# A change to a kernel

A Trainium2 kernel in Tile. Each change is traced through the code before it is run; then its result is given, and at the end why.

## The inputs

From the reference program:

~~~python
kernel_name = 'mk_cond_resid_d1_seqx_r4_d36b50'
def setup_inputs(seed: int=0):
    np.random.seed(seed)
    _w = jnp.asarray
    def _rec_inputs():
        import jax
        import jax.numpy as jnp
        _rk = jax.random.key(seed)
        x = -0.0005207 + 1.001 * jax.random.normal(jax.random.fold_in(_rk, 1), (8, 512, 256), jnp.float32)
        _lenS = 512 - jax.random.randint(jax.random.fold_in(_rk, 7), (8,), 0, max(1, 512 // 4) + 1, jnp.int32)
        _lenS2 = 512 - jax.random.randint(jax.random.fold_in(_rk, 8), (8,), 0, max(1, 512 // 4) + 1, jnp.int32)
        fside_Bx8_0 = jax.random.uniform(jax.random.fold_in(_rk, 11), (8, 8), jnp.float32, 0.0, 0.556406)
        condB_sharedgateprob = jax.random.uniform(jax.random.fold_in(_rk, 12), (8,), jnp.float32, 0.0, 0.794948)
        return (x, fside_Bx8_0, condB_sharedgateprob)
    x, fside_Bx8_0, condB_sharedgateprob = _rec_inputs()
    def _L0_cond_setup():
        import jax, jax.numpy as jnp
        import numpy as np
        E, B, S, D, F = (8, 2, 256, 256, 1024)
        key = jax.random.key(seed)
        ks = jax.random.split(key, 9)
        sc_d = 1.0 / np.sqrt(D)
        sc_f = 1.0 / np.sqrt(F)
        hidden_states = jax.random.normal(ks[0], (B, S, D), dtype=jnp.float32)
        gating_probs = jax.nn.softmax(jax.random.normal(ks[1], (B, E), dtype=jnp.float32), axis=-1)
        shared_gate_prob = jax.nn.sigmoid(jax.random.normal(ks[2], (B, 1), dtype=jnp.float32))
        Wg = jax.random.normal(ks[3], (E, D, F), dtype=jnp.float32) * sc_d
        Wu = jax.random.normal(ks[4], (E, D, F), dtype=jnp.float32) * sc_d
        Wd = jax.random.normal(ks[5], (E, F, D), dtype=jnp.float32) * sc_f
        Sg = jax.random.normal(ks[6], (D, F), dtype=jnp.float32) * sc_d
        Su = jax.random.normal(ks[7], (D, F), dtype=jnp.float32) * sc_d
        Sd = jax.random.normal(ks[8], (F, D), dtype=jnp.float32) * sc_f
        return {'hidden_states': hidden_states, 'gating_probs': gating_probs, 'shared_gate_prob': shared_gate_prob, 'Wg': Wg, 'Wu': Wu, 'Wd': Wd, 'Sg': Sg, 'Su': Su, 'Sd': Sd}
    _L0_cond_all = _L0_cond_setup()
    _L0_cond_in = {k: v for k, v in _L0_cond_all.items() if k in ('Wg', 'Wu', 'Wd', 'Sg', 'Su', 'Sd')}
    del _L0_cond_all
    return {'x': x, 'fside_Bx8_0': fside_Bx8_0, 'condB_sharedgateprob': condB_sharedgateprob, 'L0_cond_Wg': _L0_cond_in['Wg'], 'L0_cond_Wu': _L0_cond_in['Wu'], 'L0_cond_Wd': _L0_cond_in['Wd'], 'L0_cond_Sg': _L0_cond_in['Sg'], 'L0_cond_Su': _L0_cond_in['Su'], 'L0_cond_Sd': _L0_cond_in['Sd']}
~~~

## The kernel

This version passes the check below.

~~~python
from contextlib import ExitStack
import concourse.bass as bass
import concourse.tile as tile
from concourse import mybir
from concourse.bass import ts
from concourse.masks import make_identity
from concourse._compat import with_exitstack
F32 = mybir.dt.float32
AF = mybir.ActivationFunctionType
ALU = mybir.AluOpType
PSUM = bass.MemoryType.PSUM
@with_exitstack
def kernel_body(
    ctx: ExitStack,
    tc: tile.TileContext,
    x: bass.AP,
    gates: bass.AP,
    shared_gate: bass.AP,
    Wg: bass.AP,
    Wu: bass.AP,
    Wd: bass.AP,
    Sg: bass.AP,
    Su: bass.AP,
    Sd: bass.AP,
    out: bass.AP,
):
    nc = tc.nc
    B, S, D = x.shape
    E, _, F = Wg.shape
    P = 128
    NT = S // P
    NE = E + 1
    NI = 4
    GRP = F // (NI * P)
    NH = B // NI
    CI = (0.0, 1.0, -1.0, 2.0)
    PAIRS = ((1, 0), (0, 2), (3, 0), (1, 2), (3, 1), (3, 2))
    OWN = (0, 1, 2, 3, 4, 5)
    const = ctx.enter_context(tc.tile_pool(name="const", bufs=1))
    wpool = ctx.enter_context(tc.tile_pool(name="w", bufs=5))
    atpool = ctx.enter_context(tc.tile_pool(name="at", bufs=3))
    upool = ctx.enter_context(tc.tile_pool(name="u", bufs=3))
    xpool = ctx.enter_context(tc.tile_pool(name="xp", bufs=4))
    vpool = ctx.enter_context(tc.tile_pool(name="v", bufs=3))
    bpool = ctx.enter_context(tc.tile_pool(name="b", bufs=2))
    ppool = ctx.enter_context(tc.tile_pool(name="p", bufs=6))
    ddpool = ctx.enter_context(tc.tile_pool(name="dd", bufs=8))
    hpool = ctx.enter_context(tc.tile_pool(name="h", bufs=12))
    sumpool = ctx.enter_context(tc.tile_pool(name="sum", bufs=8))
    tpool = ctx.enter_context(tc.tile_pool(name="t", bufs=2))
    apool = ctx.enter_context(tc.tile_pool(name="ap", bufs=1))
    zpool = ctx.enter_context(tc.tile_pool(name="z", bufs=6))
    spool = ctx.enter_context(tc.tile_pool(name="s", bufs=4))
    dpool = ctx.enter_context(tc.tile_pool(name="d", bufs=2))
    iopool = ctx.enter_context(tc.tile_pool(name="io", bufs=2))
    dram = ctx.enter_context(
        tc.tile_pool(name="dram", bufs=1, space=bass.MemoryType.DRAM)
    )
    ps_g = ctx.enter_context(tc.tile_pool(name="ps_g", bufs=3, space=PSUM))
    ps_o = ctx.enter_context(tc.tile_pool(name="ps_o", bufs=1, space=PSUM))
    ident = const.tile([P, P], F32, name="ident")
    make_identity(nc, ident)
    gp = nc.gpsimd
    ve = nc.vector
    def weights(e):
        return (Wg[e], Wu[e], Wd[e]) if e < E else (Sg, Su, Sd)
    coef = const.tile([P, NE, B], F32, name="coef")
    gt = const.tile([P, B, E], F32, name="gt")
    sgt = const.tile([P, B], F32, name="sgt")
    def load_gates():
        nc.scalar.dma_start(
            gt.rearrange("p b e -> p (b e)"),
            gates.rearrange("b e -> (b e)").partition_broadcast(P),
        )
        nc.scalar.dma_start(sgt, shared_gate.partition_broadcast(P))
    def make_coef():
        rest = const.tile([P, B], F32, name="rest")
        gp.tensor_scalar(rest, sgt, -1.0, 1.0, ALU.mult, ALU.add)
        for e in range(E):
            gp.tensor_tensor(coef[:, e, :], gt[:, :, e], rest, ALU.mult)
        gp.tensor_copy(coef[:, E, :], sgt)
    scratch = {}
    back = {}
    made = []
    xhub = {}
    turned = [False, False]
    po_next = [0]
    held = [False, False]
    def new_po(name, turns=False):
        k = po_next[0]
        if held[k]:
            k = 1 - k
        if not turns:
            po_next[0] = 1 - k
        return ps_o.tile([P, S], F32, tag=f"po{k}", name=name), k
    def turn(bank, blocks):
        for t, block in enumerate(blocks):
            nc.tensor.transpose(bank[:, ts(t, P)], block, ident)
    def load_rows(pool, tag, b):
        rows = []
        for c in range(2):
            t = pool.tile([P, 2, D], F32, tag=tag, name=f"xin{b}_{c}")
            nc.sync.dma_start(
                t, x[b].rearrange("(p t) d -> p t d", t=NT)[:, 2 * c : 2 * c + 2, :]
            )
            rows.append(t)
        return rows
    def turn_x(h, pool, tag, loaded=None):
        rows = loaded or [load_rows(pool, tag, NI * h)]
        for i in range(NI):
            xt = xpool.tile([P, 2, S], F32, tag="x", name=f"x{h}_{i}")
            for n_, k in enumerate((0, 1) if CI[i] == 0.0 else (1, 0)):
                pt, n = new_po(f"ptx{h}_{i}_{k}", h > 0)
                turn(pt, [rows[i][t // 2][:, t % 2, ts(k, P)] for t in range(NT)])
                turned[n] = True
                if k == 1:
                    nc.scalar.copy(xt[:, 1], pt)
                elif CI[i] == 0.0:
                    ve.tensor_copy(xt[:, 0], pt)
                else:
                    ve.scalar_tensor_tensor(
                        xt[:, 0], xt[:, 1], -CI[i], pt, ALU.mult, ALU.add
                    )
                if n_ == 1:
                    xhub[h, i] = xt
                    if len(rows) < NI:
                        rows.append(load_rows(pool, tag, NI * h + i + 1))
                yield
    def add_scaled(eng, out_, v, d, B):
        if d == 1.0:
            eng.tensor_tensor(out_, v, B, ALU.add)
        else:
            ve.scalar_tensor_tensor(out_, B, d, v, ALU.mult, ALU.add)
    def make_forms(h, p):
        i, j = PAIRS[p]
        d = CI[i] - CI[j]
        v, b0, b1 = (
            zpool.tile([P, S], F32, tag="z", name=f"f{k}{h}_{p}") for k in range(3)
        )
        ve.tensor_sub(v, xhub[h, i][:, 0], xhub[h, j][:, 0])
        add_scaled(ve, b0, v, d, xhub[h, j][:, 1])
        add_scaled(gp, b1, v, d, xhub[h, i][:, 1])
        made.append((h, p, (v, b0, b1)))
    def store_made():
        for h, p, tiles in made:
            scratch[h, p] = dram.tile([P, 3, S], F32, tag=f"xs{h}_{p}", name=f"xs{h}_{p}")
            for k, t in enumerate(tiles):
                nc.sync.dma_start(scratch[h, p][:, k], t)
        made.clear()
    def x_difference(u, p):
        i, j = PAIRS[p]
        v = vpool.tile([P, S], F32, tag="v", name=f"v{u.name}_{p}")
        if (u.h, p) not in scratch:
            ve.tensor_sub(v, xhub[u.h, i][:, 0], xhub[u.h, j][:, 0])
        else:
            nc.sync.dma_start(v, scratch[u.h, p][:, 0])
        u.V[p] = v
    def x_sums(u, p):
        i, j = PAIRS[p]
        d = CI[i] - CI[j]
        v = u.V[p]
        b = bpool.tile([P, 2, S], F32, tag="b", name=f"b{u.name}_{p}")
        if (u.h, p) not in scratch:
            add_scaled(ve, b[:, 0], v, d, xhub[u.h, j][:, 1])
            add_scaled(gp, b[:, 1], v, d, xhub[u.h, i][:, 1])
            scratch[u.h, p] = dram.tile(
                [P, 3, S], F32, tag=f"xs{u.h}_{p}", name=f"xs{u.h}_{p}"
            )
            u.store.append((scratch[u.h, p], v, b))
        else:
            nc.sync.dma_start(b, scratch[u.h, p][:, 1:3])
        u.VB[p] = b
    def store_forms(u):
        for to, v, b in u.store:
            nc.sync.dma_start(to[:, 0], v)
            nc.sync.dma_start(to[:, 1:3], b)
        u.store = []
    def touch_banks():
        banks = [
            pool.tile([P, S], F32, tag=tag, name=f"touch{tag}{k}")
            for pool, tag, n in ((ps_g, "g0", 3), (ps_g, "g1", 3), (ps_o, "po0", 1), (ps_o, "po1", 1))
            for k in range(n)
        ]
        zero = zpool.tile([P, 2 * S], mybir.dt.bfloat16, tag="z", name="zero")[:, :S]
        ve.memset(zero, 0.0)
        warm = const.tile([P, 1], F32, name="warm")
        nc.scalar.activation(warm, ident[:, 0:1], AF.Silu)
        for bank in banks:
            nc.tensor.matmul(bank, zero[:, 0:P], zero, start=True, stop=True)
    class Unit:
        pass
    units = []
    for h in range(NH):
        for e in range(NE):
            for g in range(GRP):
                u = Unit()
                u.n, u.h, u.e, u.g = len(units), h, e, g
                u.opens = e == 0 and g == 0
                u.closes = e == NE - 1 and g == GRP - 1
                u.name = f"{h}_{e}_{g}"
                u.raw, u.at, u.U, u.W, u.V, u.VB = {}, {}, {}, {}, {}, {}
                u.Ps, u.Ds, u.f, u.bank, u.h_ = {}, {}, {}, {}, {}
                u.sg, u.rows, u.cols, u.X, u.store = {}, {}, {}, {}, []
                u.sums = []
                u.ad, u.Ud, u.Wd = {}, {}, {}
                units.append(u)
    def load_w(u, i):
        t = wpool.tile([P, 2, 2, P], F32, tag="w", name=f"w{u.name}_{i}")
        for m in range(2):
            nc.sync.dma_start(
                t[:, m],
                weights(u.e)[m][:, ts(NI * u.g + i, P)].rearrange(
                    "(k p) f -> p k f", p=P
                ),
            )
        u.raw[i] = t
    def make_at(u, i):
        raw = u.raw[i]
        if CI[i] == 0.0:
            u.at[i] = raw[:, :, 1]
            return
        t = atpool.tile([P, 2, P], F32, tag="at", name=f"at{u.name}_{i}")
        at_of(t, CI[i], raw[:, :, 0], raw[:, :, 1])
        u.at[i] = t
    def at_of(t, c, a, A):
        if c == -1.0:
            gp.tensor_tensor(t, A, a, ALU.subtract)
        else:
            gp.tensor_tensor(t, a, A, ALU.add)
            if c == 2.0:
                gp.tensor_tensor(t, t, a, ALU.add)
    def difference(U, p, at):
        i, j = PAIRS[p]
        d = CI[i] - CI[j]
        gp.tensor_tensor(U, at[i], at[j], ALU.subtract)
        if d != 1.0:
            nc.scalar.mul(U, U, 1.0 / d)
    def w_difference(u, p):
        U = upool.tile([P, 2, P], F32, tag="u", name=f"u{u.name}_{p}")
        difference(U, p, u.at)
        u.U[p] = U
    def w_sums(u, p):
        i, j = PAIRS[p]
        W = bpool.tile([P, 2, 2, P], F32, tag="wb", name=f"wb{u.name}_{p}")
        gp.tensor_tensor(W[:, 0], u.U[p], u.raw[i][:, :, 0], ALU.subtract)
        gp.tensor_tensor(W[:, 1], u.raw[j][:, :, 0], u.U[p], ALU.subtract)
        u.W[p] = W
    def load_d(u):
        t = dpool.tile([P, NI, D], F32, tag="wd", name=f"wd{u.name}")
        r0 = NI * u.g * P
        nc.sync.dma_start(
            t, weights(u.e)[2][r0 : r0 + NI * P].rearrange("(c p) d -> p c d", p=P)
        )
        u.raw_d = t
    def make_ad(u):
        t = dpool.tile([P, NI, P], F32, tag="ad", name=f"ad{u.name}")
        for i in range(NI):
            a, A = u.raw_d[:, i, 0:P], u.raw_d[:, i, P : 2 * P]
            if CI[i] != 0.0:
                at_of(t[:, i], CI[i], a, A)
                A = t[:, i]
            u.ad[i] = A
    def d_forms(u, p):
        lo, hi = sorted(PAIRS[p])
        U = upool.tile([P, P], F32, tag="ud", name=f"ud{u.name}_{p}")
        difference(U, p, u.ad)
        W = upool.tile([P, 2, P], F32, tag="wd", name=f"wd{u.name}_{p}")
        gp.tensor_tensor(
            W, U.unsqueeze(1).to_broadcast([P, 2, P]),
            u.raw_d[:, lo : hi + 1 : hi - lo, 0:P], ALU.subtract,
        )
        u.Ud[p] = U
        u.Wd[p] = {lo: W[:, 0], hi: W[:, 1]}
    def new_bank(u, m, name):
        return ps_g.tile([P, S], F32, tag=f"g{m}", name=f"{name}{m}_{u.name}")
    def finish(u, m, i, j, bank):
        if m == 0:
            s = spool.tile([P, S], F32, tag="sg", name=f"sg{i}{j}_{u.name}")
            nc.scalar.activation(s, bank, AF.Silu)
            u.sg[i, j] = s
        else:
            b = NI * u.h + j
            t = hpool.tile([P, S], F32, tag="h", name=f"h{i}{j}_{u.name}")
            ve.scalar_tensor_tensor(
                t, u.sg[i, j], coef[:, u.e, b : b + 1], bank, ALU.mult, ALU.mult
            )
            u.h_[i, j] = t
    def P_step(u, i, m):
        bank = new_bank(u, m, f"c{i}{i}")
        u.bank[i, i, m] = bank
        nc.tensor.matmul(
            bank, u.raw[i][:, m, 0], xhub[u.h, i][:, 0], start=True, stop=True
        )
        if i < 3:
            t = ppool.tile([P, S], F32, tag="p", name=f"P{i}{m}_{u.name}")
            nc.scalar.copy(t, bank)
            u.Ps[i, m] = t
        for p, (k, j) in enumerate(PAIRS):
            if max(k, j) == i:
                o = u.Ps[min(k, j), m]
                t = o
                if i < 3:
                    t = zpool.tile([P, S], F32, tag="z", name=f"f{k}{j}{m}_{u.name}")
                if k == i:
                    ve.tensor_sub(t, o, bank)
                else:
                    ve.tensor_sub(t, bank, o)
                u.f[p, m] = t
    def Q_step(u, i, m):
        bank = u.bank[i, i, m]
        nc.tensor.matmul(
            bank, u.at[i][:, m], xhub[u.h, i][:, 1],
            start=False, stop=True, skip_group_check=True,
        )
        finish(u, m, i, i, bank)
        t = ddpool.tile([P, S], F32, tag="dd", name=f"D{i}{m}_{u.name}")
        nc.scalar.copy(t, bank)
        u.Ds[i, m] = t
    def seed(u, p):
        i, j = PAIRS[p]
        for m in range(2):
            u.bank[j, i, m] = new_bank(u, m, f"c{j}{i}")
            nc.scalar.copy(u.bank[j, i, m], u.f[p, m])
    def R1_step(u, p, m):
        i, j = PAIRS[p]
        bank = u.bank[j, i, m]
        nc.tensor.matmul(
            bank, u.U[p][:, m], u.V[p], start=False, stop=True, skip_group_check=True
        )
        other = new_bank(u, m, f"c{i}{j}")
        u.bank[i, j, m] = other
        ve.tensor_sub(other, u.Ds[j, m], bank)
    def R_step(u, p, m, r):
        i, j = PAIRS[p] if r == 0 else PAIRS[p][::-1]
        bank = u.bank[i, j, m]
        nc.tensor.matmul(
            bank, u.W[p][:, r, m], u.VB[p][:, r],
            start=False, stop=True, skip_group_check=True,
        )
        if r == 1:
            ve.tensor_add(bank, bank, u.Ds[j, m])
        finish(u, m, i, j, bank)
    def h_sums(u, p):
        i, j = PAIRS[p]
        u.X[p] = tpool.tile([P, S], F32, tag="t", name=f"X{p}_{u.name}")
        ve.tensor_sub(u.X[p], u.h_[j, i], u.h_[i, j])
        for k, l in ((i, j), (j, i)):
            for which, n in (("rows", k), ("cols", l)):
                u.sums.append((which, n, (k, l)))
    def add_sum(u):
        which, n, at = u.sums.pop(0)
        sums = getattr(u, which)
        first = n not in sums
        if first:
            sums[n] = sumpool.tile([P, S], F32, tag="sum", name=f"{which}{n}_{u.name}")
        gp.tensor_tensor(sums[n], u.h_[n, n] if first else sums[n], u.h_[at], ALU.add)
    def flush_sums(u, which, n):
        while any(w == which and k == n for w, k, _ in u.sums):
            add_sum(u)
    combos = []
    def down(u, acc):
        def tile_of(key):
            acc[key] = apool.tile(
                [P, S], F32, tag=f"acc{key[0]}{key[1]}", name=f"acc{key[0]}{key[1]}_{u.h}"
            )
            return acc[key]
        def put(key, bank, s):
            if key not in acc:
                if s == 1.0:
                    nc.scalar.copy(tile_of(key), bank)
                else:
                    nc.scalar.mul(tile_of(key), bank, s)
            elif s == 1.0:
                ve.tensor_add(acc[key], bank, acc[key])
            elif s == -1.0:
                ve.tensor_sub(acc[key], acc[key], bank)
            else:
                ve.scalar_tensor_tensor(acc[key], bank, s, acc[key], ALU.mult, ALU.add)
        def carried(key, w, b):
            po, k = new_po(f"{key[0]}{key[1]}_{u.name}")
            seeded = key in acc and not turned[k]
            turned[k] = False
            if seeded:
                nc.scalar.copy(po, acc[key])
            nc.tensor.matmul(
                po, w, b, start=not seeded, stop=True, skip_group_check=seeded
            )
            if seeded:
                nc.scalar.copy(acc[key], po)
            else:
                put(key, po, 1.0)
        def single(key, w, b):
            po, k = new_po(f"{key[0]}{key[1]}_{u.name}")
            turned[k] = False
            nc.tensor.matmul(po, w, b, start=True, stop=True)
            return po, k
        def pair(p):
            i, j = PAIRS[p]
            d = CI[i] - CI[j]
            A, k = single(("r", p), u.Wd[p][i], u.h_[i, j])
            put(("B", j), A, d)
            held[k] = True
            yield
            if p in OWN:
                carried(("S", p), u.Wd[p][j], u.h_[j, i])
            else:
                o, _ = single(("s", p), u.Wd[p][j], u.h_[j, i])
                put(("B", i), o, -d)
                put(("V", p), o, -1.0)
            yield
            nc.tensor.matmul(
                A, u.Ud[p], u.X[p], start=False, stop=True, skip_group_check=True
            )
            put(("V", p), A, 1.0)
            held[k] = False
            po_next[0] = 1 - k
            if u.closes:
                V, b = acc["V", p], (acc["b", i], acc["b", j])
                if p in OWN:
                    combos.append((V, -1.0, acc["S", p]))
                    combos.append((acc["B", i], -d, acc["S", p]))
                combos.append((b[0], 1.0, V))
                combos.append((b[1], -1.0, V))
            yield
        def ends_of(i):
            if CI[i] != 0.0:
                combos.append((acc["B", i], -CI[i], acc["b", i]))
            combos.append((u.h, i, acc))
        for p in range(5):
            yield from pair(p)
        for what in ("p0", "q0", "p1", "q1", 5, "q2", "p2", "q3", "p3"):
            if what == 5:
                yield from pair(5)
                continue
            i = int(what[1])
            if what[0] == "p":
                flush_sums(u, "rows", i)
                carried(("b", i), u.raw_d[:, i, 0:P], u.rows[i])
            else:
                flush_sums(u, "cols", i)
                po, _ = single(("q", i), u.ad[i], u.cols[i])
                put(("B", i), po, 1.0)
            if u.closes and what in ("q0", "q1", "p2", "p3"):
                ends_of(i)
            yield
    def combine():
        to, s, what = combos.pop(0)
        if not isinstance(s, float):
            h, i, acc = to, s, what
            for r in (0, 1):
                ends[h, i, r] = acc["bB"[r], i]
        elif s in (1.0, -1.0):
            ve.tensor_tensor(to, to, what, ALU.add if s > 0 else ALU.subtract)
        else:
            ve.scalar_tensor_tensor(to, what, s, to, ALU.mult, ALU.add)
    BACK = [(0, 1), (0, 0), (1, 1), (2, 1), (1, 0), (2, 0), (3, 1), (3, 0)]
    def block_of(a, b, r):
        return a[b].rearrange("(p t) d -> p t d", t=NT)[:, :, ts(r, P)]
    def load_back(h, i, r, pool=None, tag="io"):
        if (h, i, r) not in back:
            xr = (pool or iopool).tile([P, NT, P], F32, tag=tag, name=f"xr{h}_{i}_{r}")
            nc.sync.dma_start(xr, block_of(x, NI * h + i, r))
            back[h, i, r] = xr
        return back[h, i, r]
    def turn_back(h, i, r):
        b = NI * h + i
        block = ends.pop((h, i, r))
        xr = load_back(h, i, r)
        if h + 1 < NH:
            pt, n = new_po(f"pto{b}_{r}", True)
            turned[n] = True
        else:
            pt = ps_g.tile([P, S], F32, tag=f"g{r}", name=f"pto{b}_{r}")
        turn(pt, [block[:, ts(t, P)] for t in range(NT)])
        if h + 1 < NH:
            t = iopool.tile([P, S], F32, tag="to", name=f"to{b}_{r}", bufs=1)
            nc.scalar.copy(t, pt)
            gp.tensor_tensor(xr, t.rearrange("p (t d) -> p t d", t=NT), xr, ALU.add)
        else:
            ve.tensor_add(xr, pt.rearrange("p (t d) -> p t d", t=NT), xr)
        nc.sync.dma_start(block_of(out, b, r), xr)
        n = BACK.index((i, r)) + 1
        if h + 1 < NH and n < len(BACK):
            load_back(h, *BACK[n])
    def gate_up(u, nxt):
        def differences(p):
            x_difference(u, p)
            w_difference(u, p)
        def sums(p):
            x_sums(u, p)
            w_sums(u, p)
        for p, make in ((0, w_difference), (0, w_sums), (1, w_difference), (1, w_sums)):
            make(u, p)
        if u.n:
            make_at(u, 3)
        w_difference(u, 2)
        ahead = ((0, x_difference), (0, x_sums), (1, x_difference), (1, x_sums), (2, x_difference))
        if u.n:
            for p, make in ahead:
                make(u, p)
        for kind, i in (
            ("Q", 0), ("P", 1), ("P", 2), ("Q", 1), ("Q", 2), ("P", 3), ("R", 0), ("Q", 3),
        ):
            if kind == "P" and i == 3:
                seed(u, 0)
            for m in range(2):
                if kind == "Q":
                    Q_step(u, i, m)
                elif kind == "P":
                    P_step(u, i, m)
                    if u.n == 0 and m == 1 and i in (1, 3):
                        for p, make in ahead[:2] if i == 1 else ahead[2:]:
                            make(u, p)
                    if m == 1 and i == 3:
                        make_ad(u)
                else:
                    R1_step(u, 0, m)
                yield
        for p in range(len(PAIRS)):
            last = p + 1 == len(PAIRS)
            if p + 3 < len(PAIRS):
                differences(p + 3)
            d_forms(u, p)
            if nxt is not None:
                if p >= 2:
                    load_w(nxt, p - 2)
                    if p < 5:
                        make_at(nxt, p - 2)
            store_forms(u)
            if p == 5:
                store_made()
            if not last:
                seed(u, p + 1)
            for m in range(2):
                if not last:
                    R1_step(u, p + 1, m)
                elif nxt is not None:
                    P_step(nxt, 0, m)
                yield
                for r in range(2):
                    R_step(u, p, m, r)
                    if m == 1 and r == 1:
                        h_sums(u, p)
                        if p + 2 < len(PAIRS):
                            sums(p + 2)
                    yield
    HUB = "GGD" * 8
    BLOCK = "GGDGGDGGD"
    ORDER = HUB + BLOCK * 6
    FIRST = "TGGTGGTGG" + "G" * 16 + BLOCK * 5
    TAKE = 22
    ends = {}
    since_close = 1000
    BACK_AT = (5, 7, 9, 13, 15, 18, 21, 24)
    HAND = {mybir.EngineType.PE, mybir.EngineType.Pool}
    by_hand = ExitStack()
    by_hand.enter_context(
        tc.manual_schedule(engines=HAND | {mybir.EngineType.Activation})
    )
    load_gates()
    touch_banks()
    loaded = []
    for i in range(NI):
        loaded.append(load_rows(hpool, "h", i))
        load_w(units[0], i)
    turning = turn_x(0, hpool, "h", loaded)
    for _ in range(2):
        next(turning)
    for m in range(2):
        P_step(units[0], 0, m)
    make_coef()
    for i in range(NI):
        make_at(units[0], i)
    behind, acc = iter(()), {}
    for u in units:
        final = u.closes
        if u.opens and u.h:
            since_close = 0
        nxt = units[u.n + 1] if u.n + 1 < len(units) else None
        g = gate_up(u, nxt)
        nG = 0
        for what in ORDER if u.n else FIRST:
            if what == "G":
                if nG == 2:
                    load_d(u)
                if nG == TAKE:
                    for _ in behind:
                        pass
                    if u.opens:
                        acc = {}
                    behind = down(u, acc)
                if final and nxt is not None:
                    if nG == 18:
                        turning = turn_x(u.h + 1, iopool, "io")
                    if nG >= 18 and nG % 3 == 0:
                        next(turning, None)
                    if nG in (33, 39, 45):
                        make_forms(u.h + 1, (nG - 33) // 6)
                    if nG in (39, 45, 51):
                        store_made()
                if nG > TAKE and nG % 2 == 0 and len(u.sums) > 0:
                    add_sum(u)
                if nG < TAKE and u.n and units[u.n - 1].sums:
                    add_sum(units[u.n - 1])
                next(g)
                nG += 1
            elif what == "T":
                for _ in range(2):
                    next(turning, None)
            else:
                next(behind, None)
                since_close += 1
                for _ in range(2 if nxt is not None else len(combos)):
                    if combos:
                        combine()
                if since_close in BACK_AT:
                    turn_back(u.h - 1, *BACK[BACK_AT.index(since_close)])
        for _ in g:
            pass
        if u.n == 0:
            by_hand.close()
            by_hand.enter_context(tc.manual_schedule(engines=HAND))
        for _ in turning:
            pass
    for n, at in enumerate(BACK):
        load_back(NH - 1, *at, *((zpool, "z") if n < 6 else (iopool, "io")))
    for _ in behind:
        while combos:
            combine()
    for i, r in ((0, 0), (0, 1), (1, 0), (1, 1), (2, 0), (2, 1), (3, 0), (3, 1)):
        turn_back(NH - 1, i, r)
    by_hand.close()
_INS = [
    "x",
    "fside_Bx8_0",
    "condB_sharedgateprob",
    "L0_cond_Wg",
    "L0_cond_Wu",
    "L0_cond_Wd",
    "L0_cond_Sg",
    "L0_cond_Su",
    "L0_cond_Sd",
]
_OUTS = [((8, 512, 256), "float32")]
def kernel(**inputs):
    import numpy as _np
    import concourse.bacc as _bacc
    import concourse.tile as _tile
    from concourse import mybir as _mybir
    from concourse.bass_utils import run_bass_kernel_spmd as _run
    nc = _bacc.Bacc("TRN2", target_bir_lowering=False, num_devices=1)
    arrays, args = {}, []
    for name in _INS:
        a = _np.ascontiguousarray(inputs[name])
        arrays[f"in_{name}_dram"] = a
        args.append(nc.dram_tensor(f"in_{name}_dram", a.shape, _mybir.dt.from_np(a.dtype), kind="ExternalInput").ap())
    for i, (shape, dtype) in enumerate(_OUTS):
        dt = _mybir.dt.from_np(_np.dtype(dtype))
        args.append(nc.dram_tensor(f"out_{i}_dram", shape, dt, kind="ExternalOutput").ap())
    with _tile.TileContext(nc) as tc:
        kernel_body(tc, *args)
    r = _run(nc, [arrays], core_ids=[0])
    got = tuple(r.results[0][f"out_{i}_dram"] for i in range(len(_OUTS)))
    return got[0]
~~~

## The check

Each version is built for the chip and then run in the instruction-level simulator with its race detector on. The run must end, and the outputs must be finite and agree with the reference within bounds. A version can fail by a data race, a semaphore race, a deadlock, NaN or inf, wrong values, a read of memory that it has not written, or a refusal by the build. The simulator fills memory that was never written with NaN and refuses most reads of bytes that still belong to an earlier tile. Tile gives a tile its slot at its first write; tiles of one tag take their slots in the order in which the code first writes them, while other ready work may be reordered; a deadlock over slots is found when the kernel is built. The race detector takes semaphore waits and drains, with what follows from them, as order. Queue order serves between TensorE's matmuls and transposes, except in the row-tile case below; on another engine it does not order a compute instruction's write after an earlier compute instruction's read, whatever the distance. It also counts as data races, when nothing orders them, two engines on one PSUM bank and 32-partition quadrant, reads included; two matmuls from different row tiles of one tiling mode into one bank and quadrant; and two Pool instructions in which different Q7 cores both read or both write the same 16 partitions, the cores being counted from each operand's start partition. A wait on an engine's compute instruction covers its earlier compute instructions. Most reads of SBUF or PSUM bytes last written under another tensor's name are refused, padding included.

## Change 1, to the kernel above

~~~diff
--- before.py
+++ after.py
@@ -45,7 +45,7 @@
     bpool = ctx.enter_context(tc.tile_pool(name="b", bufs=2))
     ppool = ctx.enter_context(tc.tile_pool(name="p", bufs=6))
     ddpool = ctx.enter_context(tc.tile_pool(name="dd", bufs=8))
-    hpool = ctx.enter_context(tc.tile_pool(name="h", bufs=12))
+    hpool = ctx.enter_context(tc.tile_pool(name="h", bufs=10))
     sumpool = ctx.enter_context(tc.tile_pool(name="sum", bufs=8))
     tpool = ctx.enter_context(tc.tile_pool(name="t", bufs=2))
     apool = ctx.enter_context(tc.tile_pool(name="ap", bufs=1))
@@ -126,11 +126,6 @@
                     if len(rows) < NI:
                         rows.append(load_rows(pool, tag, NI * h + i + 1))
                 yield
-    def add_scaled(eng, out_, v, d, B):
-        if d == 1.0:
-            eng.tensor_tensor(out_, v, B, ALU.add)
-        else:
-            ve.scalar_tensor_tensor(out_, B, d, v, ALU.mult, ALU.add)
     def make_forms(h, p):
         i, j = PAIRS[p]
         d = CI[i] - CI[j]
@@ -138,8 +133,10 @@
             zpool.tile([P, S], F32, tag="z", name=f"f{k}{h}_{p}") for k in range(3)
         )
         ve.tensor_sub(v, xhub[h, i][:, 0], xhub[h, j][:, 0])
-        add_scaled(ve, b0, v, d, xhub[h, j][:, 1])
-        add_scaled(gp, b1, v, d, xhub[h, i][:, 1])
+        if d != 1.0:
+            ve.tensor_scalar(v, v, 1.0 / d, None, ALU.mult)
+        ve.tensor_add(b0, v, xhub[h, j][:, 1])
+        gp.tensor_tensor(b1, v, xhub[h, i][:, 1], ALU.add)
         made.append((h, p, (v, b0, b1)))
     def store_made():
         for h, p, tiles in made:
@@ -151,18 +148,20 @@
         i, j = PAIRS[p]
         v = vpool.tile([P, S], F32, tag="v", name=f"v{u.name}_{p}")
         if (u.h, p) not in scratch:
+            d = CI[i] - CI[j]
             ve.tensor_sub(v, xhub[u.h, i][:, 0], xhub[u.h, j][:, 0])
+            if d != 1.0:
+                ve.tensor_scalar(v, v, 1.0 / d, None, ALU.mult)
         else:
             nc.sync.dma_start(v, scratch[u.h, p][:, 0])
         u.V[p] = v
     def x_sums(u, p):
         i, j = PAIRS[p]
-        d = CI[i] - CI[j]
         v = u.V[p]
         b = bpool.tile([P, 2, S], F32, tag="b", name=f"b{u.name}_{p}")
         if (u.h, p) not in scratch:
-            add_scaled(ve, b[:, 0], v, d, xhub[u.h, j][:, 1])
-            add_scaled(gp, b[:, 1], v, d, xhub[u.h, i][:, 1])
+            ve.tensor_add(b[:, 0], v, xhub[u.h, j][:, 1])
+            gp.tensor_tensor(b[:, 1], v, xhub[u.h, i][:, 1], ALU.add)
             scratch[u.h, p] = dram.tile(
                 [P, 3, S], F32, tag=f"xs{u.h}_{p}", name=f"xs{u.h}_{p}"
             )
@@ -229,21 +228,22 @@
             gp.tensor_tensor(t, a, A, ALU.add)
             if c == 2.0:
                 gp.tensor_tensor(t, t, a, ALU.add)
-    def difference(U, p, at):
-        i, j = PAIRS[p]
-        d = CI[i] - CI[j]
-        gp.tensor_tensor(U, at[i], at[j], ALU.subtract)
-        if d != 1.0:
-            nc.scalar.mul(U, U, 1.0 / d)
     def w_difference(u, p):
+        i, j = PAIRS[p]
         U = upool.tile([P, 2, P], F32, tag="u", name=f"u{u.name}_{p}")
-        difference(U, p, u.at)
+        gp.tensor_tensor(U, u.at[i], u.at[j], ALU.subtract)
         u.U[p] = U
     def w_sums(u, p):
         i, j = PAIRS[p]
+        d = CI[i] - CI[j]
         W = bpool.tile([P, 2, 2, P], F32, tag="wb", name=f"wb{u.name}_{p}")
-        gp.tensor_tensor(W[:, 0], u.U[p], u.raw[i][:, :, 0], ALU.subtract)
-        gp.tensor_tensor(W[:, 1], u.raw[j][:, :, 0], u.U[p], ALU.subtract)
+        a = [u.raw[k][:, :, 0] for k in (i, j)]
+        if d != 1.0:
+            for r in range(2):
+                nc.scalar.mul(W[:, r], a[r], d)
+                a[r] = W[:, r]
+        gp.tensor_tensor(W[:, 0], u.U[p], a[0], ALU.subtract)
+        gp.tensor_tensor(W[:, 1], a[1], u.U[p], ALU.subtract)
         u.W[p] = W
     def load_d(u):
         t = dpool.tile([P, NI, D], F32, tag="wd", name=f"wd{u.name}")
@@ -253,21 +253,29 @@
         )
         u.raw_d = t
     def make_ad(u):
-        t = dpool.tile([P, NI, P], F32, tag="ad", name=f"ad{u.name}")
+        a, A = u.raw_d[:, :, 0:P], u.raw_d[:, :, P : 2 * P]
+        t = dpool.tile([P, NI - 1, P], F32, tag="ad", name=f"ad{u.name}")
         for i in range(NI):
-            a, A = u.raw_d[:, i, 0:P], u.raw_d[:, i, P : 2 * P]
+            u.ad[i] = A[:, i]
             if CI[i] != 0.0:
-                at_of(t[:, i], CI[i], a, A)
-                A = t[:, i]
-            u.ad[i] = A
+                u.ad[i] = t[:, i - 1]
+                at_of(u.ad[i], CI[i], a[:, i], A[:, i])
+        u.da = {1.0: lambda k: a[:, k]}
+        for d in (2.0, 3.0):
+            ends_ = [k for p in PAIRS for k in p if CI[p[0]] - CI[p[1]] == d]
+            lo, hi = min(ends_), max(ends_) + 1
+            t = dpool.tile([P, hi - lo, P], F32, tag=f"a{d:.0f}", name=f"a{d:.0f}{u.name}", bufs=1)
+            nc.scalar.mul(t, a[:, lo:hi], d)
+            u.da[d] = lambda k, t=t, lo=lo: t[:, slice(k.start - lo, k.stop - lo, k.step)]
     def d_forms(u, p):
-        lo, hi = sorted(PAIRS[p])
-        U = upool.tile([P, P], F32, tag="ud", name=f"ud{u.name}_{p}")
-        difference(U, p, u.ad)
-        W = upool.tile([P, 2, P], F32, tag="wd", name=f"wd{u.name}_{p}")
+        i, j = PAIRS[p]
+        lo, hi = min(i, j), max(i, j)
+        U = upool.tile([P, P], F32, tag="ud", name=f"ud{u.name}_{p}", bufs=5)
+        gp.tensor_tensor(U, u.ad[i], u.ad[j], ALU.subtract)
+        W = upool.tile([P, 2, P], F32, tag="wd", name=f"wd{u.name}_{p}", bufs=5)
         gp.tensor_tensor(
             W, U.unsqueeze(1).to_broadcast([P, 2, P]),
-            u.raw_d[:, lo : hi + 1 : hi - lo, 0:P], ALU.subtract,
+            u.da[CI[i] - CI[j]](slice(lo, hi + 1, hi - lo)), ALU.subtract,
         )
         u.Ud[p] = U
         u.Wd[p] = {lo: W[:, 0], hi: W[:, 1]}
@@ -398,14 +406,14 @@
             i, j = PAIRS[p]
             d = CI[i] - CI[j]
             A, k = single(("r", p), u.Wd[p][i], u.h_[i, j])
-            put(("B", j), A, d)
+            put(("B", j), A, 1.0)
             held[k] = True
             yield
             if p in OWN:
                 carried(("S", p), u.Wd[p][j], u.h_[j, i])
             else:
                 o, _ = single(("s", p), u.Wd[p][j], u.h_[j, i])
-                put(("B", i), o, -d)
+                put(("B", i), o, -1.0)
                 put(("V", p), o, -1.0)
             yield
             nc.tensor.matmul(
@@ -418,9 +426,9 @@
                 V, b = acc["V", p], (acc["b", i], acc["b", j])
                 if p in OWN:
                     combos.append((V, -1.0, acc["S", p]))
-                    combos.append((acc["B", i], -d, acc["S", p]))
-                combos.append((b[0], 1.0, V))
-                combos.append((b[1], -1.0, V))
+                    combos.append((acc["B", i], -1.0, acc["S", p]))
+                combos.append((b[0], 1.0 / d, V))
+                combos.append((b[1], -1.0 / d, V))
             yield
         def ends_of(i):
             if CI[i] != 0.0:
@@ -428,7 +436,7 @@
             combos.append((u.h, i, acc))
         for p in range(5):
             yield from pair(p)
-        for what in ("p0", "q0", "p1", "q1", 5, "q2", "p2", "q3", "p3"):
+        for what in ("p0", "q0", 5, "q1", "p1", "q2", "p2", "q3", "p3"):
             if what == 5:
                 yield from pair(5)
                 continue
@@ -440,7 +448,7 @@
                 flush_sums(u, "cols", i)
                 po, _ = single(("q", i), u.ad[i], u.cols[i])
                 put(("B", i), po, 1.0)
-            if u.closes and what in ("q0", "q1", "p2", "p3"):
+            if u.closes and what in ("q0", "p1", "p2", "p3"):
                 ends_of(i)
             yield
     def combine():
@@ -498,6 +506,7 @@
         if u.n:
             for p, make in ahead:
                 make(u, p)
+        step = 0
         for kind, i in (
             ("Q", 0), ("P", 1), ("P", 2), ("Q", 1), ("Q", 2), ("P", 3), ("R", 0), ("Q", 3),
         ):
@@ -511,16 +520,18 @@
                     if u.n == 0 and m == 1 and i in (1, 3):
                         for p, make in ahead[:2] if i == 1 else ahead[2:]:
                             make(u, p)
-                    if m == 1 and i == 3:
-                        make_ad(u)
                 else:
                     R1_step(u, 0, m)
+                step += 1
+                if step == 2:
+                    make_ad(u)
+                if step in (3, 5, 7, 9, 11, 13):
+                    d_forms(u, (step - 3) // 2)
                 yield
         for p in range(len(PAIRS)):
             last = p + 1 == len(PAIRS)
             if p + 3 < len(PAIRS):
                 differences(p + 3)
-            d_forms(u, p)
             if nxt is not None:
                 if p >= 2:
                     load_w(nxt, p - 2)
@@ -529,6 +540,8 @@
             store_forms(u)
             if p == 5:
                 store_made()
+                if nxt is not None:
+                    load_d(nxt)
             if not last:
                 seed(u, p + 1)
             for m in range(2):
@@ -551,7 +564,7 @@
     TAKE = 22
     ends = {}
     since_close = 1000
-    BACK_AT = (5, 7, 9, 13, 15, 18, 21, 24)
+    BACK_AT = (4, 7, 10, 13, 15, 18, 21, 24)
     HAND = {mybir.EngineType.PE, mybir.EngineType.Pool}
     by_hand = ExitStack()
     by_hand.enter_context(
@@ -568,6 +581,7 @@
         next(turning)
     for m in range(2):
         P_step(units[0], 0, m)
+    load_d(units[0])
     make_coef()
     for i in range(NI):
         make_at(units[0], i)
@@ -581,8 +595,6 @@
         nG = 0
         for what in ORDER if u.n else FIRST:
             if what == "G":
-                if nG == 2:
-                    load_d(u)
                 if nG == TAKE:
                     for _ in behind:
                         pass
~~~

### Trace

1. The diff in order:
 - hpool tag "h" goes from 12 to 10 slots.
 - `add_scaled` goes. `make_forms` and `x_difference` scale v by 1/d on VectorE, and b1 is always added on Pool.
 - `w_difference` no longer scales U. `w_sums` scales the raw halves by d on ScalarE inside W.
 - `make_ad` shrinks "ad" to 3 blocks and adds tags "a2" and "a3" (bufs=1).
 - `d_forms` gives "ud" and "wd" bufs=5 and reads `u.da`.
 - `pair` and `combos` change factors. Pair 5 moves before q1, and `ends_of(1)` moves to p1.
 - `gate_up` calls `make_ad` at step 2 and `d_forms` at steps 3 to 13. `load_d` moves into the previous unit.
 - `BACK_AT` becomes (4, 7, 10, 13, ...).

2. Algebra. Old R product: (U/d − a)(v + dB). New: (U − da)(v/d + B), which is equal. R1: U·(v/d), equal. Down side: Ud and Wd are both d times larger, so `put(("B", j), A, 1.0)` replaces d, V and S are d times larger, and b takes ±1/d. B[i] takes −S. Values agree.

3. `u.da` indices. d is 1, 1, 2, 2, 1, 3 for the six pairs. For d=2, lo=0 and hi=4, and pair (3,0) takes 0:4:3. For d=3, lo=2 and hi=4, and pair (3,2) takes 0:2:1. "ad" uses t[:, i-1] for i=1..3. All are in bounds and written first by `scalar.mul` or `at_of`.

4. Space in bytes per partition: const about 1152, w 10240, at 3072, u/ud/wd 3072+2560+5120, x 16384, v 6144, b/wb 12288, p 12288, dd 16384, h 20480, sum 16384, t 4096, acc 20×2048=40960, z 12288, s 8192, dpool 8192+3072+2048+1024, io/to 6144. The total is 211584 against about 208 KiB, which the Trainium skill's SBUF page gives as usable. It fits by about 1,200.

5. Counting D steps. ORDER puts a D after every second G, 52 G and 26 D. `down(u)` starts at nG=22, so its D#1 follows G count 24, and D#15 closes the unit with pairs 0..4 done. In the next unit D#16 p0, #17 q0, #18–20 pair 5, #21 q1, #22 p1, #23 q2, #24 p2, #25 q3, #26 p3, the last at G count 22. That fits.

6. Is tag "h" too small at 10? Unit 0: 8 x-row tiles plus one h before the last turning; fine. Steady state: sums left over at a unit start are 10, popped at nG 0..9. In the unit, 4 diagonals plus pairs 0 and 1 give 8 at nG 27. Pool sums then free tiles faster than they come. Ten suffices.

7. `ends` keys. since_close=2 (q0) queues the mark for i=0, popped at once, before the turn at 4. Pair 5 at 5 queues four, gone by 6. p1 at 7 gives i=1, used at 10. p2 at 9 serves 13. No missing key.

8. Slots of "ud". Each unit makes six forms with five slots. `if step in (3, 5, 7, 9, 11, 13)` gives `d_forms(u, 0..5)` at nG 2, 4, 6, 8, 10, 12. Form 4 needs the previous pair 5's Ud, last read at D#20, G count 10: in time. Form 5 at nG=12 finds forms 0..4 of its own unit live, so it needs Ud[0] of the same unit, whose last reader is the matmul `A, u.Ud[p], u.X[p]` in `pair(0)`'s third step: D#3 of `down(u)`, G count 28.

9. Pool is in `HAND`, so everything coded for Pool after nG=12 stands behind that. Does PE need any of it before G count 28? In an ordinary unit: U[3] is read at nG 28 and W[2], VB[2] at nG 29, both after D#3. U[2], W[1] and VB[1] are made at the start of the unit. Previous sums ended by nG 9. In unit 0 ScalarE is also in hand order, but its muls for W[2] and W[3] wait only for earlier PE reads. An ordinary unit stalls Pool yet goes on.

10. Unit 18 (opens h=1) also has `turn_back`, which uses Pool: `t = iopool.tile(..., tag="to", ..., bufs=1)`, `nc.scalar.copy(t, pt)`, `gp.tensor_tensor(xr, t..., xr, ALU.add)`. since_close is 1 at G count 2, so:
 - 4 → G count 8: the Pool add precedes form 5.
 - 7 → G count 14: its ScalarE copy gets "to"; its Pool add is coded after form 5 and waits behind it.
 - 10 → G count 20: four transposes fill a po bank; the ScalarE copy needs "to", still owned by turn 7 until that add has run.

11. Which bank does turn 10 use? At since_close 10 the q3 `single` takes bank k and sets `po_next` to 1−k. `new_po(..., True)` takes 1−k without moving `po_next`. At 11, p3's `carried` calls `new_po` and gets 1−k again, one slot per tag. With `turned` true its first write is the PE matmul. It must wait until turn 10's copy has read the bank.

12. Closing the ring: PE's p3 matmul (11) waits for the copy of turn 10; that copy waits for "to", held until Pool's add of turn 7; Pool's add stands behind `d_forms(u, 5)`; that waits for Ud[0], freed by PE's pair 0 third step at since_close 14, coded after p3 on PE. PE and Pool are both held to code order, so nothing reorders out of it. Before the change, form 3 with three slots came at nG 34, after D#3, so no such ring existed.

13. Other places: raw_d with 2 slots is loaded at nG 46, when `down(u-1)` is over; a2 and a3 are rewritten after the previous unit's forms. z slots for `make_forms` are freed by stores at 39 and 45. These close.

14. Weighing: arithmetic, bounds and space hold. The slot ring in unit 18 follows from fixed orders and one-slot tags, so it should be met on every schedule, when the kernel is built. Forecast: deadlock over slots.

Verdict before the run: it deadlocks (chance of passing: 6 in 100).

### Result

The version deadlocked.

~~~text
DeadlockException: Deadlock detected!
Tile wd1_0_1_9357 (needed by I-9358, InstDMACopy from kernel.py::251) is waiting for a slot of tag 'wd' of pool 'd' (bufs=2); all of that tag's slots are held by wd0_8_1_8197, wd1_0_0_8776.
Tile ud1_0_0_5_8994 (needed by I-8995, InstTensorTensor from kernel.py::274) is waiting for a slot of tag 'ud' of pool 'u' (bufs=5); all of that tag's slots are held by ud1_0_0_0_8876, ud1_0_0_1_8899, ud1_0_0_2_8921, ud1_0_0_3_8954, ud1_0_0_4_8977.
Tile xr0_2_1_9069 (needed by I-9070, InstDMACopy from kernel.py::470) is waiting for a slot of tag 'io' of pool 'io' (bufs=2); all of that tag's slots are held by xr0_0_0_8946, xr0_1_1_9015.
Tile v1_0_0_5_9158 (needed by I-9159, InstTensorTensor from kernel.py::152) is waiting for a slot of tag 'v' of pool 'v' (bufs=3); all of that tag's slots are held by v1_0_0_2_8841, v1_0_0_3_9030, v1_0_0_4_9091.
Tile to1_1_9065 (needed by I-9066, InstTensorCopy from kernel.py::485) is waiting for a slot of tag 'to' of pool 'io' (bufs=1); all of that tag's slots are held by to0_0_9011.
Tile b3_0_8_1_9087 (needed by I-9088, InstMatmult from kernel.py::393) is waiting for a slot of tag 'po1' of pool 'ps_o' (bufs=1); all of that tag's slots are held by pto1_1_9060.
Tile wb1_0_0_3_9148 (needed by I-9149, InstActivation from kernel.py::243) is waiting for a slot of tag 'wb' of pool 'b' (bufs=2); all of that tag's slots are held by wb1_0_0_1_8825, wb1_0_0_2_9082.
Tile b1_0_0_3_9144 (needed by I-9145, InstTensorTensor from kernel.py::163) is waiting for a slot of tag 'b' of pool 'b' (bufs=2); all of that tag's slots are held by b1_0_0_1_8839, b1_0_0_2_9080.
Tile w1_0_1_2_9296 (needed by I-9297, InstDMACopy from kernel.py::209) is waiting for a slot of tag 'w' of pool 'w' (bufs=5); all of that tag's slots are held by w1_0_0_1_8632, w1_0_0_2_8714, w1_0_0_3_8773, w1_0_1_0_9163, w1_0_1_1_9228.
If the tiles on a line above must be live at the same time, raise bufs= for their tag or give some of them another tag.
[cut]
~~~

## Trying a fix

Steps 8 to 12 found it: ud1_0_0_5 is form 5 of unit 18, refused while forms 0 to 4 hold all five; to1_1 and b3_0_8_1 are the ring's ScalarE and PE ends. Six slots for both form tags need 1536 bytes against about 1,200 free, so form 5 must follow D#3.

~~~diff
--- before.py
+++ after.py
@@ -526,5 +526,5 @@
                 if step == 2:
                     make_ad(u)
-                if step in (3, 5, 7, 9, 11, 13):
+                if step in (3, 5, 7, 9, 11):
                     d_forms(u, (step - 3) // 2)
                 yield
@@ -533,4 +533,6 @@
             if p + 3 < len(PAIRS):
                 differences(p + 3)
+            if p == 2:
+                d_forms(u, 5)
             if nxt is not None:
                 if p >= 2:
~~~

The start of `p == 2` is coded after G count 28, behind D#3, which frees Ud[0]; Wd[0] is free from D#2. The Pool adds of turns 4, 7, 10 and 13 now stand ahead of form 5. Its use, D#18 to D#20, comes in the next unit, whose form 4 follows D#20. Space stays 211584. Ten "h" slots past unit 18 and all values are untested by the run; recounting shows no overrun, so the remaining risk is moderate. Chance of passing: 87 in 100.

The patched version passed the check.

The run confirms the patch: the ring is gone and no second fault shows, with ten "h" slots. It was not run on a chip. It cures the fault and gives up only form 5's early place. "Form 5 must follow D#3" is too strong: in `turn_back`, the final half's `ve.tensor_add(xr, pt...)` used for both halves would drop "to" and Pool from the ring.

## Why change 1 failed

Rule, from the code and the setup: PE and Pool are in `HAND`, so they keep the written order, and a tile waits for a slot of its tag. A blocked first write therefore holds back all that is coded behind it on its engine.

In the kernel before the change, form 3 of three slots came at nG 34, after the step at G count 28 that releases form 0, and each turn's Pool add was free to run.

On a chip. The build stops while the instructions are being ordered, so no program exists and nothing reaches a chip.

The trace in hindsight. The forecast was right. Steps 8 to 12 decided it. Recounted and holding: 18 units per half, so unit 18 is 1_0_0; 52 G and 26 D; D#3 at G count 28; form 5 at nG 12; turns at G counts 8, 14 and 20; 211584 bytes with about 1,200 left. The doubt that the deadlock left open, whether ten "h" slots suffice (step 6), is settled for the check: the patched version keeps `bufs=10` and passed.

To carry over. When tiles are made earlier on a hand-ordered queue, count the slots against all that are live at once; if they fall short, find the instruction, on whatever engine, that frees one of them first, and check that nothing which must come before it depends on work queued behind the blocked write.
